# Graph attention layer with gathered sparse neighbours and a dense fallback

A Trainium2 kernel in raw Bass, and a series of changes to it. Each change is traced through the code, then its result is given.

The kernel walks over `T` row tiles of 128 rows; for each it normalises `x`, scans the adjacency mask for the neighbours of every row and gathers the key and value rows of the first eight into `edges[b]`. The vector engine forms the scores and weights, the scalar engine forms exponentials and diagonal matrices, and the tensor engine sums the weighted values in `p_ctx` and projects them into `p_out`. Rows with more than eight neighbours are noted in `records` and computed again as one rest tile, numbered `T`, with sixteen slots, whose result is scattered into `out`. A verdict at the end selects a dense path where the sparse assumptions do not hold. Buffers with index `b` alternate between even and odd tiles, and counting semaphores, most of them raised once per tile, order the five instruction queues.

## The inputs

The reference program's inputs, by name, type and shape:

~~~text
x: float32 [4096, 512]
adj: float32 [4096, 4096]
L0_gnn_key: float32 [4096, 512]
L0_gnn_value: float32 [4096, 512]
L0_gnn_Wq: float32 [512, 512]
L0_gnn_bq: float32 [512]
L0_gnn_Wk: float32 [512, 512]
L0_gnn_bk: float32 [512]
L0_gnn_Wv: float32 [512, 512]
L0_gnn_bv: float32 [512]
L0_gnn_Wm: float32 [512, 512]
L0_gnn_bm: float32 [512]
~~~

## The kernel

This version passes the check below. Parts that the changes do not touch are left out, as marked.

~~~python
from contextlib import ExitStack
import concourse.bass as bass
from concourse import mybir
F32 = mybir.dt.float32
BF16 = mybir.dt.bfloat16
U32 = mybir.dt.uint32
I32 = mybir.dt.int32
ALU = mybir.AluOpType
ACT = mybir.ActivationFunctionType
AX = mybir.AxisListType
P = 128
MASKED = -1e9
THRESHOLD = 1e-5
EPS = 1e-5
TOP = 8
SLOTS = TOP
REST = 2 * TOP
FAR = 1000
GROUPS = 4
def graph_attention(nc, x, adj, keyT, valueT, kv, wq, wk, wv, wmT, bq, bk, bv, bm, records, out):
    N, D = x.shape
    T = N // P
    C = D // P
    W = 512
    J = N // W
    G = W // P
    INV = 1.0 / float(N) ** 0.5
    GW = N // GROUPS
    PARTS = 2
    SCAN = 2 * GROUPS + 8
    DOTS = SLOTS + 9
    HALF = SLOTS // 2
    assert N % (2 * P) == 0 and D == W and T > 6 and C * PARTS == 8
    with ExitStack() as ctx:
        def sb(name, shape, dt=F32):
            return ctx.enter_context(nc.sbuf_tensor(name, shape, dt))
        def sem(name):
            return ctx.enter_context(nc.semaphore(name))
# ... lines 39 to 101 left out
        blank = sb("blank", [P, REST + 1], U32)
        negatives = sb("negatives", [P, T])
        dots = sb("dots", [P, REST])
        scaled = sb("scaled", [P, REST])
        low = sb("low", [P, REST])
        masked = [sb("masked", [P, SLOTS + 1]), sb("masked_rest", [P, REST + 1])]
        row_max = sb("row_max", [P, 1])
        neg_max = sb("neg_max", [P, 1])
        e_t = [sb("e_t", [P, SLOTS + 1]), sb("e_rest", [P, REST + 1])]
        above_w0 = sb("above_w0", [P, REST])
        weight = sb("weight", [P, REST])
        w0 = sb("w0", [P, 1])
        part_sums = sb("part_sums", [P, C, PARTS])
        weight_sum = sb("weight_sum", [P, 1])
        row_sum = sb("row_sum", [P, 1])
        inv_sum = sb("inv_sum", [P, 1])
        verdict = sb("verdict", [P, 8])
        verdict_i = sb("verdict_i", [P, 1], I32)
        bank = [ctx.enter_context(nc.psum_tensor(f"bank{i}", [P, W], F32)) for i in range(8)]
        p_turn, p_proj, p_shift, p_place, p_ctx, p_out, p_turn_ctx, p_spare = bank
        p_scores_weights = [p_place, p_out, p_turn_ctx, p_spare]
        p_out_weights = [p_out, p_turn_ctx, p_spare, p_ctx]
        weights_in = sem("weights_in")
        late_weights_in = sem("late_weights_in")
        zeros_made = sem("zeros_made")
# ... lines 127 to 149 left out
        columns_made = sem("columns_made")
        used_made = sem("used_made")
        place_summed = sem("place_summed")
        place_made = sem("place_made")
        flagged_made = sem("flagged_made")
        recorded = [sem(f"recorded{b}") for b in range(2)]
        edges_in = [[sem(f"edges_in{b}_{h}") for h in range(2)] for b in range(2)]
        dot_step = sem("dot_step")
        max_made = sem("max_made")
        exp_made = sem("exp_made")
        weights_made = sem("weights_made")
        diag_made = sem("diag_made")
        ctx_summed = sem("ctx_summed")
        ctx_made = sem("ctx_made")
        ctx_turned = sem("ctx_turned")
        ctxT_made = sem("ctxT_made")
        out_summed = sem("out_summed")
        out_read = sem("out_read")
        x_bias_made = sem("x_bias_made")
        out_made = sem("out_made")
        out_stored = [sem(f"out_stored{b}") for b in range(2)]
        rest_listed = sem("rest_listed")
        rest_in = sem("rest_in")
        rest_edges_in = [sem(f"rest_edges_in{h}") for h in range(2)]
        rest_used = sem("rest_used")
        rest_stored = sem("rest_stored")
        verdict_step = sem("verdict_step")
        verdict_summed = sem("verdict_summed")
        verdict_made = sem("verdict_made")
        below = out_t[1]
        d_probs_T = x_t[1], x_bias[1]
        d_names = ("keys_in values_in x_in adj_in x_used adj_used stats_step stats_made rstd_made h_made turned "
                   "turn_read q_summed q_made scores_summed scores_read mask_step max_made exp_made probs_turned "
                   "probs_read ctx_summed ctx_made out_summed out_made out_stored").split()
        d = {name: sem(f"d_{name}") for name in d_names}
        p_scores, p_probs = (p_place, p_out), (p_turn_ctx, p_spare)
        def if_dense(eng):
            eng.wait_ge(verdict_made, 1)
            return eng.If(eng.value_load(verdict_i[0:1, 0:1], min_val=0, max_val=1) < 1)
        def dense_sync(sp):
            with if_dense(sp):
# ... lines 191 to 193 left out
                with sp.Fori(0, T) as t:
# ... lines 195 to 198 left out
                    sp.dma_start(adj_t[:, :], adj[bass.ds(row, P), :]).then_inc(d["adj_in"], 16)
                    sp.wait_ge(d["out_made"], t + 1)
                    sp.dma_start(out[bass.ds(row, P), :], out_t[0][:, :]).then_inc(d["out_stored"], 16)
                sp.wait_ge(d["out_stored"], 16 * T + 16)
        def dense_gpsimd(pool):
            with if_dense(pool), pool.Fori(0, T) as t:
                pool.wait_ge(d["stats_made"], t + 1)
                nc.gpsimd.tensor_tensor(rstd[:, :], var_eps[:, :], half[:, :], ALU.pow).then_inc(d["rstd_made"], 1)
        def dense_scalar(act):
            def read_turned(to, n):
                act.wait_ge(d["turned"], n)
                nc.scalar.copy(to[:, :, :], p_turn[:, :].rearrange("p (c n) -> p c n", c=C)).then_inc(d["turn_read"], 1)
            with if_dense(act), act.Fori(0, T) as t:
                act.wait_ge(d["stats_made"], t + 1)
                nc.scalar.activation(h_t[:, :], x_t[0][:, :], ACT.Relu, bias=neg_mean[:, :]).then_inc(d["h_made"], 1)
                read_turned(hT, 3 * t + 1)
                read_turned(ctxT, 3 * t + 2)
                for j in range(J):
                    act.wait_ge(d["scores_summed"], J * t + j + 1)
                    nc.scalar.activation(scores[:, j * W:(j + 1) * W], p_scores[j % 2][:, :], ACT.Identity,
                                         bias=shift[:, :], scale=INV).then_inc(d["scores_read"], 1)
                act.wait_ge(d["max_made"], t + 1)
                nc.scalar.activation(scores[:, :], scores[:, :], ACT.Exp, bias=neg_max[:, :],
                                     accum_out=row_sum[:, :]).then_inc(d["exp_made"], 1)
                read_turned(ctxT, 3 * t + 3)
        def dense_vector(dve):
            STATS, MASKS = 3, 4 * J + 1
            with if_dense(dve):
                dve.sem_inc(d["x_used"], 1)
                dve.sem_inc(d["adj_used"], 1)
                with dve.Fori(0, T) as t:
# ... lines 230 to 234 left out
                    nc.vector.tensor_scalar(neg_mean[:, :], mean_var[:, 0:1], -1.0, None, ALU.mult).then_inc(d["stats_step"], 1)
                    nc.vector.tensor_scalar(var_eps[:, :], mean_var[:, 1:2], EPS, None, ALU.add).then_inc(d["stats_made"], 1)
                    dve.wait_ge(d["q_summed"], t + 1)
                    dve.wait_ge(d["rstd_made"], t + 1)
                    nc.vector.scalar_tensor_tensor(q_t[:, :], p_proj[:, :], rstd[:, :], b_scores[:, :],
                                                   ALU.mult, ALU.add).then_inc(d["q_made"], 1)
                    nc.vector.scalar_tensor_tensor(shift[:, :], p_shift[:, 0:1], rstd[:, :], b_shift[:, :],
                                                   ALU.mult, ALU.add).then_inc(d["q_made"], 1)
                    dve.wait_ge(d["adj_in"], 16 * t + 16)
                    for j in range(J):
# ... lines 245 to 253 left out
                        dve.wait_ge(d["mask_step"], n + 3)
                        nc.vector.tensor_tensor(own, own, below[:, :], ALU.add).then_inc(d["mask_step"], 1)
                    dve.wait_ge(d["mask_step"], MASKS * t + 4 * J)
                    nc.vector.tensor_scalar(mean_var[:, 0:1], shift[:, :], 1.0, None, ALU.mult).then_inc(d["adj_used"], 1)
# ... lines 258 to 265 left out
                    dve.wait_ge(d["ctx_made"], 2 * t + 1)
                    dve.wait_ge(d["ctx_summed"], t + 1)
                    nc.vector.tensor_scalar(ctx_t[:, :], p_ctx[:, :], inv_sum[:, :], None, ALU.mult).then_inc(d["ctx_made"], 1)
                    nc.vector.tensor_tensor(x_bias[0][:, :], x_t[0][:, :], b_out[:, :], ALU.add).then_inc(d["x_used"], 1)
                    dve.wait_ge(d["x_used"], t + 2)
                    dve.wait_ge(d["out_summed"], t + 1)
                    dve.wait_ge(d["out_stored"], 16 * t + 16)
                    nc.vector.tensor_tensor(out_t[0][:, :], p_proj[:, :], x_bias[0][:, :], ALU.add).then_inc(d["out_made"], 1)
        def dense_tensor(pe):
            def turn(source, into, count):
                for c in range(C):
                    last = nc.tensor.transpose(into[:, c * P:(c + 1) * P], source[:, c * P:(c + 1) * P], ident[:, :])
                last.then_inc(count, 1)
            with if_dense(pe):
                pe.wait_ge(d["keys_in"], 16)
                pe.wait_ge(d["values_in"], 16)
                with pe.Fori(0, T) as t:
# ... lines 283 to 303 left out
                    for j in range(J):
# ... lines 305 to 309 left out
                        for g in range(G):
                            last = nc.tensor.matmul(p_ctx[:, :], d_probs_T[j % 2][:, g * P:(g + 1) * P],
                                                    values[:, j * G + g, :],
                                                    start=(j == 0 and g == 0), stop=(j == J - 1 and g == G - 1))
                    last.then_inc(d["ctx_summed"], 1)
                    pe.wait_ge(d["ctx_made"], 2 * t + 2)
                    turn(ctx_t, p_turn, d["turned"])
                    pe.wait_ge(d["turn_read"], 3 * t + 3)
                    for c in range(C):
                        last = nc.tensor.matmul(p_proj[:, :], ctxT[:, c, :], w_out[:, c, :], start=(c == 0), stop=(c == C - 1))
                    last.then_inc(d["out_summed"], 1)
        block = ctx.enter_context(nc.Block())
        LAST = T - 1
        PRODUCTS = 2 * C + 4
        def alone(eng, *waits):
            waits = [(semaphore, value if isinstance(value, int) else eng.to_reg(value)) for semaphore, value in waits]
            eng.wait_ge(consts_made, 1)
            for semaphore, value in waits:
                eng.wait_ge(semaphore, value)
        @block.sync
        def _(sp):
            def load_x(t, b):
                sp.dma_start(x_t[b][:, :], x[bass.ts(t, P), :]).then_inc(x_in[b], 16)
            def load_mask(t, b):
                sp.dma_start(mask[b], adj[bass.ts(t, P), :]).then_inc(mask_in[b], 16)
# ... lines 335 to 344 left out
            def load_part(i):
                src = valueT[i // PARTS * P:(i // PARTS + 1) * P, i % PARTS * (N // PARTS):(i % PARTS + 1) * (N // PARTS)]
                sp.dma_start(part[i], src).then_inc(part_in[i], 16)
# ... lines 348 to 353 left out
            def next_mask(t, b):
                sp.wait_ge(mask_scanned, t - 1)
                sp.wait_ge(mask_checked, t - 1)
                load_mask(t, b)
            def next_x(t, b):
                sp.wait_ge(x_bias_made, t - 1)
                sp.wait_ge(h_made, t - 1)
                load_x(t, b)
            def store(t, b):
                sp.wait_ge(out_made, t + 1)
                sp.dma_start(out[bass.ts(t, P), :], out_t[b][:, :]).then_inc(out_stored[b], 16)
            next_mask(2, 0)
            sp.wait_ge(x_kept, 1)
# ... lines 367 to 375 left out
            next_mask(4, 0)
            with sp.Fori(1, T // 2 - 2) as u:
                for b in range(2):
                    store(2 * u + b - 2, b)
                    next_x(2 * u + b + 2, b)
                    next_mask(2 * u + b + 3, 1 - b)
            store(T - 6, 0)
            next_x(T - 2, 0)
            next_mask(T - 1, 1)
            store(T - 5, 1)
            next_x(T - 1, 1)
            store(T - 4, 0)
            store(T - 3, 1)
            for b in range(2):
                sp.wait_ge(recorded[b], 16 * (T // 2))
            sp.dma_start(record[0][:, :], records).then_inc(rest_listed, 16)
            store(T - 2, 0)
            store(T - 1, 1)
            for b in range(2):
                sp.wait_ge(out_stored[b], 16 * (T // 2) + 16)
            sp.wait_ge(rest_stored, 16)
            dense_sync(sp)
        @block.gpsimd
        def _(pool):
            for tile, value in ((ident, 0.0), (ones, 1.0), (before, 1.0), (half, -0.5), (expected, 1.0),
                                (flagged, 0.0), (masked[0], MASKED), (masked[1], MASKED)):
                nc.gpsimd.memset(tile[:], value).then_inc(zeros_made, 1)
            for g in range(GROUPS):
                nc.gpsimd.memset(group_top[:, g, :], float(N - g * GW)).then_inc(zeros_made, 1)
            nc.gpsimd.iota(row_numbers[:, :], pattern=[[P, T]], base=0, channel_multiplier=1).then_inc(zeros_made, 1)
            nc.gpsimd.iota(blank[:, :], pattern=[[0, REST + 1]], base=N, channel_multiplier=0).then_inc(zeros_made, 1)
            made = 8 + GROUPS + 2
            pool.wait_ge(zeros_made, made)
# ... lines 409 to 414 left out
            nc.gpsimd.affine_select(out=before[:, :], in_=before[:, :], compare_op=ALU.not_equal, fill=-float(FAR),
                                    base=0, pattern=[[1, P]], channel_multiplier=-1).then_inc(zeros_made, 1)
            pool.wait_ge(zeros_made, made + 4)
            nc.gpsimd.memset(half[:, :], -0.5).then_inc(consts_made, 1)
            nc.gpsimd.memset(edges[0], 0.0).then_inc(zeros_made, 1)
            def make_rstd(t):
                pool.wait_ge(stats_made, t + 1)
                nc.gpsimd.tensor_tensor(rstd[:, :], var_eps[:, :], half[:, :], ALU.pow).then_inc(rstd_made, 1)
            def gather_slot(into, column, arrived):
                nc.gpsimd.indirect_dma_start(
                    out=into, out_offset=None, in_=kv, in_offset=bass.IndirectOffsetOnAxis(ap=column, axis=0),
                    bounds_check=N - 1, oob_is_err=False).then_inc(arrived, 16)
            def gather(t, b, *free):
                alone(pool, (columns_made, t + 1), *free)
                for s in range(SLOTS):
                    gather_slot(edges[b][:, s, :], record[b][:, s:s + 1], edges_in[b][s // HALF])
            def add_bias(t, b):
                if not (isinstance(t, int) and t < 2):
                    pool.wait_ge(out_made, t - 1)
                nc.gpsimd.tensor_tensor(x_bias[b][:, :], x_t[b][:, :], b_out[:, :], ALU.add).then_inc(x_bias_made, 1)
            def finish(t, b):
                pool.wait_ge(out_read, t + 1)
                pool.wait_ge(x_bias_made, t + 1)
                nc.gpsimd.tensor_tensor(out_t[b][:, :], out_t[b][:, :], x_bias[b][:, :], ALU.add).then_inc(out_made, 1)
            def note(t, b):
                alone(pool, (place_made, t + 1))
                nc.gpsimd.indirect_dma_start(
                    out=records, out_offset=bass.IndirectOffsetOnAxis(ap=place_of[b][:, :], axis=0),
                    in_=record[b][:, :], in_offset=None,
                    bounds_check=P - 1, oob_is_err=False).then_inc(recorded[b], 16)
            def keep_x(t):
                pool.wait_ge(h_made, t + 1)
                nc.gpsimd.tensor_copy(x_bias[t][:, :], x_t[t][:, :]).then_inc(x_kept, 1)
            make_rstd(0)
            keep_x(0)
# ... lines 450 to 460 left out
            pool.wait_ge(products_read, 2 * C + 3)
            nc.gpsimd.tensor_tensor(b_out[:, :], b_out[:, :], bm_wide, ALU.add).then_inc(bias_done, 1)
            pool.wait_ge(bias_done, 1)
            pool.wait_ge(x_kept, 2)
            for t in range(2):
                nc.gpsimd.tensor_tensor(x_bias[t][:, :], x_bias[t][:, :], b_out[:, :], ALU.add).then_inc(x_bias_made, 1)
            make_rstd(2)
            gather(2, 0, (ctx_summed, 1))
            note(2, 0)
            def step(u, b):
                t = 2 * u + b
                finish(t - 2, b)
                make_rstd(t + 1)
                add_bias(t, b)
                gather(t + 1, 1 - b, (ctx_summed, t))
                note(t + 1, 1 - b)
            with pool.Fori(1, T // 2 - 1) as u:
                step(u, 0)
                step(u, 1)
            step(T // 2 - 1, 0)
            finish(LAST - 2, 1)
            add_bias(LAST, 1)
            pool.wait_ge(rest_listed, 16)
            pool.wait_ge(h_made, LAST)
            nc.gpsimd.indirect_dma_start(
                out=x_t[0][:, :], out_offset=None, in_=x,
                in_offset=bass.IndirectOffsetOnAxis(ap=record[0][:, REST:REST + 1], axis=0),
                bounds_check=N - 1, oob_is_err=False).then_inc(rest_in, 16)
            pool.wait_ge(mask_scanned, T)
            pool.wait_ge(mask_checked, T)
            for s in range(SLOTS, REST):
                gather_slot(rest_edges[1][:, s - SLOTS, :], record[0][:, s:s + 1], rest_edges_in[1])
            pool.wait_ge(ctx_summed, LAST)
            for s in range(SLOTS):
                gather_slot(rest_edges[0][:, s, :], record[0][:, s:s + 1], rest_edges_in[0])
            finish(LAST - 1, 0)
            make_rstd(T)
            pool.wait_ge(rest_in, 16)
            add_bias(T, 0)
            finish(LAST, 1)
            finish(T, 0)
            pool.wait_ge(out_made, T + 1)
            for b in range(2):
                pool.wait_ge(out_stored[b], 16 * (T // 2) + 16)
            nc.gpsimd.indirect_dma_start(
                out=out, out_offset=bass.IndirectOffsetOnAxis(ap=record[0][:, REST:REST + 1], axis=0),
                in_=out_t[0][:, :], in_offset=None,
                bounds_check=N - 1, oob_is_err=False).then_inc(rest_stored, 16)
            pool.wait_ge(rest_stored, 16)
            dense_gpsimd(pool)
        @block.scalar
        def _(act):
            def make_h(t, b):
                act.wait_ge(stats_made, t + 1)
                nc.scalar.activation(h_t[:, :], x_t[b][:, :], ACT.Relu, bias=neg_mean[:, :]).then_inc(h_made, 1)
            def turn_h(t):
                act.wait_ge(h_turned, t + 1)
                nc.scalar.copy(hT[:, :, :], p_turn[:, :].rearrange("p (c n) -> p c n", c=C)).then_inc(hT_made, 1)
            def check_mask(u, b):
                act.wait_ge(mask_in[b], 16 * u + 16)
                nc.scalar.activation(junk, mask[b], ACT.Relu, scale=-1.0,
                                     accum_out=negatives[:, bass.ds(2 * u + b, 1)]).then_inc(mask_checked, 1)
            def read_ctx(t):
                act.wait_ge(ctx_turned, t + 1)
                nc.scalar.copy(ctxT[:, :, :], p_turn_ctx[:, :].rearrange("p (c n) -> p c n", c=C)).then_inc(ctxT_made, 1)
            def exponentials(t, masked_t, e):
                act.wait_ge(max_made, t + 1)
                nc.scalar.activation(e[:, :], masked_t[:, :], ACT.Exp, bias=neg_max[:, :]).then_inc(exp_made, 1)
            def diagonals(t, slots):
                act.wait_ge(weights_made, t + 1)
                if not (isinstance(t, int) and t == 0):
                    act.wait_ge(ctx_summed, t)
                for s in range(slots):
                    ins = nc.scalar.activation(diag[:, s, :], ident[:, :], ACT.Copy, scale=weight[:, s:s + 1])
                    if (s + 1) % (slots // 2) == 0:
                        ins.then_inc(diag_made, 1)
            def sum_part(i):
                act.wait_ge(part_in[i], 16)
                act.wait_ge(mask_checked, 2 if i < 6 else 3)
                if i >= 2:
                    act.wait_ge(parts_summed, i - 1)
                nc.scalar.activation(junk[:, i % 2 * (N // PARTS):(i % 2 + 1) * (N // PARTS)], part[i], ACT.Identity,
                                     accum_out=part_sums[:, i // PARTS, i % PARTS:i % PARTS + 1]).then_inc(parts_summed, 1)
            def read_product(into, c, banks, before):
                act.wait_ge(products, before + c + 1)
                nc.scalar.copy(into[:, c, :], banks[c][:, :]).then_inc(products_read, 1)
            act.wait_ge(consts_made, 1)
# ... lines 548 to 566 left out
            turn_h(1)
            def read_out(t, u, b):
                act.wait_ge(out_summed, t + 1)
                act.wait_ge(out_stored[b], 16 * u + 16)
                nc.scalar.copy(out_t[b][:, :], p_out[:, :]).then_inc(out_read, 1)
            for i in range(1, 4):
                sum_part(i)
# ... lines 574 to 595 left out
            exponentials(1, masked[0], e_t[0])
            def step(u, b):
                t = 2 * u + b
                diagonals(t - 1, SLOTS)
                read_out(t - 2, u - 1, b)
                check_mask(u + b, 1 - b)
                make_h(t + 1, 1 - b)
                turn_h(t + 1)
                read_ctx(t - 1)
                exponentials(t, masked[0], e_t[0])
# ... lines 606 to 610 left out
            read_out(LAST - 2, T // 2 - 2, 1)
            read_ctx(LAST - 1)
            exponentials(LAST, masked[0], e_t[0])
            make_h(T, 0)
            turn_h(T)
            diagonals(LAST, SLOTS)
            read_out(LAST - 1, T // 2 - 1, 0)
            read_ctx(LAST)
            read_out(LAST, T // 2 - 1, 1)
            exponentials(T, masked[1], e_t[1])
            diagonals(T, REST)
            read_ctx(T)
            read_out(T, T // 2, 0)
            dense_scalar(act)
        @block.vector
        def _(dve):
            def row_stats(t, b, *loaded):
                alone(dve, *loaded)
                nc.vector.bn_stats(stats[:, :], x_t[b][:, :]).then_inc(stats_step, 1)
            def mean_and_var(t):
                alone(dve, (stats_step, 3 * t + 1))
                nc.vector.bn_aggr(mean_var[:, :], stats[:, :]).then_inc(stats_step, 1)
            def mean_out(t):
                dve.wait_ge(stats_step, 3 * t + 2)
                if not (isinstance(t, int) and t == 0):
                    dve.wait_ge(h_made, t)
                    dve.wait_ge(rstd_made, t)
                nc.vector.tensor_scalar(neg_mean[:, :], mean_var[:, 0:1], -1.0, None, ALU.mult).then_inc(stats_step, 1)
            def var_out(t):
                nc.vector.tensor_scalar(var_eps[:, :], mean_var[:, 1:2], EPS, None, ALU.add).then_inc(stats_made, 1)
            def find_largest(b, g):
                nc.vector.max(cand[:, g, :], mask[b][:, g * GW:(g + 1) * GW]).then_inc(scan_step, 1)
            def find_columns(t, b):
                alone(dve, (scan_step, SCAN * t + GROUPS))
                for g in range(GROUPS):
                    ins = nc.vector.max_index(where[:, g, :], cand[:, g, :], mask[b][:, g * GW:(g + 1) * GW])
                    ins.then_inc(scan_step if g < GROUPS - 1 else mask_scanned, 1)
            def make_keys(t):
                dve.wait_ge(mask_scanned, t + 1)
                nc.vector.tensor_tensor(key_of[:, :, :], group_top[:, :, :], where[:, :, :], ALU.subtract).then_inc(scan_step, 1)
                nc.vector.tensor_tensor(is_expected[:, :, :], cand[:, :, :], expected[:, :, :], ALU.is_equal).then_inc(scan_step, 1)
# ... lines 652 to 660 left out
            def first_top(t):
                alone(dve, (scan_step, SCAN * t + 2 * GROUPS + 2))
                nc.vector.max(top_key[:, 0:TOP], edge_key[:, :, :]).then_inc(scan_step, 1)
            def drop_top(t):
                alone(dve, (scan_step, SCAN * t + 2 * GROUPS + 4))
                nc.vector.match_replace(later_key[:, :, :], top_key[:, 0:TOP], edge_key[:, :, :], 0.0).then_inc(scan_step, 1)
            def second_top(t):
                alone(dve, (scan_step, SCAN * t + 2 * GROUPS + 5))
                nc.vector.max(top_key[:, TOP:REST], later_key[:, :, :]).then_inc(scan_step, 1)
            def make_record(t, u, b):
                dve.wait_ge(scan_step, SCAN * t + 2 * GROUPS + 6)
                if not (isinstance(u, int) and u == 0):
                    dve.wait_ge(recorded[b], 16 * u)
                nc.vector.tensor_scalar(record[b][:, 0:REST], top_key[:, :], -1.0, float(N), ALU.mult, ALU.add).then_inc(columns_made, 1)
                nc.vector.tensor_scalar(used[b][:, :], top_key[:, :], 0.0, None, ALU.is_gt).then_inc(used_made, 1)
                nc.vector.tensor_copy(record[b][:, REST:REST + 1], row_numbers[:, bass.ds(t, 1)]).then_inc(scan_step, 1)
                nc.vector.scalar_tensor_tensor(more_all[:, bass.ds(t, 1), :].rearrange("p a n -> p (a n)"),
                                               edge_key[:, :, :].rearrange("p g n -> p (g n)"), top_key[:, REST - 1:REST],
                                               edge_key[:, :, :].rearrange("p g n -> p (g n)"),
                                               ALU.is_lt, ALU.mult).then_inc(scan_step, 1)
            def make_place(t, b):
                dve.wait_ge(place_summed, t + 1)
                nc.vector.tensor_scalar(place_of[b][:, :], p_place[:, 0:1], float(FAR), None, ALU.add).then_inc(place_made, 1)
            def count_flagged(b):
                nc.vector.tensor_tensor(flagged[:, :], flagged[:, :], used[b][:, SLOTS:SLOTS + 1], ALU.add).then_inc(flagged_made, 1)
            def read_q(t):
                dve.wait_ge(q_summed, t + 1)
                dve.wait_ge(rstd_made, t + 1)
                nc.vector.scalar_tensor_tensor(q_t[:, :], p_proj[:, :], rstd[:, :], b_scores[:, :],
                                               ALU.mult, ALU.add).then_inc(q_made, 1)
            def read_shift():
                nc.vector.scalar_tensor_tensor(shift[:, :], p_shift[:, 0:1], rstd[:, :], b_shift[:, :],
                                               ALU.mult, ALU.add).then_inc(q_made, 1)
            def dot(t, i, s, key_rows):
                if i == 0:
                    dve.wait_ge(q_made, 2 * t + 2)
                if i >= 2:
                    dve.wait_ge(dot_step, DOTS * t + i - 1)
                nc.vector.tensor_tensor_reduce(out=product[i % 2], in0=key_rows, in1=q_t[:, :],
                                               scale=INV, scalar=0.0, op0=ALU.mult, op1=ALU.add,
                                               accum_out=dots[:, s:s + 1]).then_inc(dot_step, 1)
            def add_shift(t, used_t, slots):
                dve.wait_ge(dot_step, DOTS * t + slots)
                nc.vector.scalar_tensor_tensor(scaled[:, 0:slots], dots[:, 0:slots], shift[:, :], used_t[:, 0:slots],
                                               ALU.add, ALU.mult).then_inc(dot_step, 1)
            def below_threshold(t, slots):
                dve.wait_ge(dot_step, DOTS * t + slots + 1)
                nc.vector.tensor_scalar(low[:, 0:slots], scaled[:, 0:slots], THRESHOLD, MASKED, ALU.is_lt, ALU.mult).then_inc(dot_step, 1)
            def above_minus_threshold(t, slots):
                dve.wait_ge(dot_step, DOTS * t + slots + 2)
                nc.vector.scalar_tensor_tensor(low[:, 0:slots], scaled[:, 0:slots], -THRESHOLD, low[:, 0:slots],
                                               ALU.is_gt, ALU.mult).then_inc(dot_step, 1)
            def mask_low(t, masked_t, slots):
                dve.wait_ge(dot_step, DOTS * t + slots + 3)
                nc.vector.tensor_tensor(masked_t[:, 0:slots], scaled[:, 0:slots], low[:, 0:slots], ALU.add).then_inc(dot_step, 1)
            def maximum(t, masked_t, slots):
                dve.wait_ge(dot_step, DOTS * t + slots + 4)
                nc.vector.reduce_max(row_max[:, :], masked_t[:, :], AX.X).then_inc(dot_step, 1)
            def maximum_out(t, slots):
                dve.wait_ge(dot_step, DOTS * t + slots + 5)
                nc.vector.tensor_scalar(neg_max[:, :], row_max[:, :], -1.0, None, ALU.mult).then_inc(max_made, 1)
            def subtract_w0(t, e, slots):
                dve.wait_ge(exp_made, t + 1)
                nc.vector.tensor_scalar(above_w0[:, 0:slots], e[:, 0:slots], e[:, slots:slots + 1], 0.0,
                                        ALU.subtract, ALU.add, accum_out=weight_sum[:, :]).then_inc(dot_step, 1)
            def sum_row(t, e, slots):
                dve.wait_ge(dot_step, DOTS * t + slots + 6)
                nc.vector.scalar_tensor_tensor(row_sum[:, :], e[:, slots:slots + 1], float(N), weight_sum[:, :],
                                               ALU.mult, ALU.add).then_inc(dot_step, 1)
            def invert_sum(t, slots):
                dve.wait_ge(dot_step, DOTS * t + slots + 7)
                nc.vector.reciprocal(inv_sum[:, :], row_sum[:, :]).then_inc(dot_step, 1)
            def make_weights(t, e, slots):
                dve.wait_ge(dot_step, DOTS * t + slots + 8)
                nc.vector.tensor_tensor(w0[:, :], e[:, slots:slots + 1], inv_sum[:, :], ALU.mult).then_inc(dot_step, 1)
                nc.vector.tensor_scalar(weight[:, 0:slots], above_w0[:, 0:slots], inv_sum[:, :], None, ALU.mult).then_inc(weights_made, 1)
            def read_ctx(t):
                dve.wait_ge(ctx_summed, t + 1)
                nc.vector.scalar_tensor_tensor(ctx_t[:, :], value_sum, w0[:, :], p_ctx[:, :],
                                               ALU.mult, ALU.add).then_inc(ctx_made, 1)
            dve.wait_ge(consts_made, 1)
            row_stats(0, 0, (x_in[0], 16))
# ... lines 743 to 773 left out
            for s in range(SLOTS):
                if s % HALF == 0:
                    dve.wait_ge(edges_in[0][s // HALF], 16 * HALF)
                dot(0, s, s, edges[0][:, s, 0:D])
            add_shift(0, used[0], SLOTS)
# ... lines 779 to 786 left out
            maximum_out(0, SLOTS)
            def step(u, b):
                t = 2 * u + b
                un, bn = (u + 1, 0) if b else (u, 1)
                key_rows = [edges[b][:, s, 0:D] for s in range(SLOTS)]
                row_stats(t + 1, bn, (x_in[bn], 16 * un + 16), (mask_in[bn], 16 * un + 16))
                find_largest(bn, 0)
                subtract_w0(t - 1, e_t[0], SLOTS)
                mean_and_var(t + 1)
                sum_row(t - 1, e_t[0], SLOTS)
                mean_out(t + 1)
                invert_sum(t - 1, SLOTS)
                var_out(t + 1)
                make_weights(t - 1, e_t[0], SLOTS)
                for g in range(1, GROUPS):
                    find_largest(bn, g)
                find_columns(t + 1, bn)
                make_keys(t + 1)
                dve.wait_ge(edges_in[b][0], 16 * HALF * u + 16 * HALF)
                dot(t, 0, 0, key_rows[0])
                keep_edges(t + 1)
                dot(t, 1, 1, key_rows[1])
                first_top(t + 1)
                dot(t, 2, 2, key_rows[2])
                drop_top(t + 1)
                dot(t, 3, 3, key_rows[3])
                second_top(t + 1)
                make_record(t + 1, un, bn)
                if isinstance(t, int) and t == 1:
                    dve.wait_ge(products_read, PRODUCTS)
                read_ctx(t - 1)
                dve.wait_ge(edges_in[b][1], 16 * HALF * u + 16 * HALF)
                for s in range(HALF, SLOTS):
                    dot(t, s, s, key_rows[s])
                add_shift(t, used[b], SLOTS)
                read_q(t + 1)
                below_threshold(t, SLOTS)
                read_shift()
                above_minus_threshold(t, SLOTS)
                make_place(t + 1, bn)
                mask_low(t, masked[0], SLOTS)
                count_flagged(bn)
                maximum(t, masked[0], SLOTS)
                maximum_out(t, SLOTS)
# ... lines 831 to 835 left out
            def weights(t, e, slots):
                subtract_w0(t, e, slots)
                sum_row(t, e, slots)
                invert_sum(t, slots)
                make_weights(t, e, slots)
            def end_scores(t, used_t, masked_t, slots):
                add_shift(t, used_t, slots)
                below_threshold(t, slots)
                above_minus_threshold(t, slots)
                mask_low(t, masked_t, slots)
                maximum(t, masked_t, slots)
                maximum_out(t, slots)
            weights(LAST - 1, e_t[0], SLOTS)
            for s in range(SLOTS):
                if s % HALF == 0:
                    dve.wait_ge(edges_in[1][s // HALF], 16 * HALF * (T // 2))
                dot(LAST, s, s, edges[1][:, s, 0:D])
            read_ctx(LAST - 1)
# ... lines 854 to 857 left out
            var_out(T)
            nc.vector.tensor_scalar(used[0][:, :], record[0][:, 0:REST], float(N), None, ALU.is_lt).then_inc(rest_used, 1)
            weights(LAST, e_t[0], SLOTS)
            read_q(T)
            read_shift()
            dve.wait_ge(rest_edges_in[1], 16 * (REST - SLOTS))
            for i, s in enumerate(range(SLOTS, REST)):
                dot(T, i, s, rest_edges[1][:, s - SLOTS, 0:D])
            read_ctx(LAST)
            dve.wait_ge(rest_edges_in[0], 16 * SLOTS)
            for s in range(SLOTS):
                dot(T, REST - SLOTS + s, s, rest_edges[0][:, s, 0:D])
            dve.wait_ge(rest_used, 1)
            end_scores(T, used[0], masked[1], REST)
            weights(T, e_t[1], REST)
            nc.vector.reduce_sum(verdict[:, 0:1], odd_all, AX.XY).then_inc(verdict_step, 1)
            nc.vector.reduce_sum(verdict[:, 1:2], more_all, AX.XY).then_inc(verdict_step, 1)
            dve.wait_ge(mask_checked, T)
            nc.vector.reduce_sum(verdict[:, 2:3], negatives[:, :], AX.X).then_inc(verdict_step, 1)
            dve.wait_ge(verdict_step, 3)
            nc.vector.reduce_sum(verdict[:, 3:4], verdict[:, 0:3], AX.X).then_inc(verdict_step, 1)
            dve.wait_ge(verdict_step, 4)
            nc.vector.tensor_scalar(verdict[:, 4:5], verdict[:, 3:4], 0.0, None, ALU.is_equal).then_inc(verdict_step, 1)
            read_ctx(T)
            dve.wait_ge(verdict_summed, 1)
            nc.vector.tensor_scalar(verdict[:, 5:6], p_place[:, 1:2], float(P), None, ALU.is_equal).then_inc(verdict_step, 1)
            nc.vector.tensor_scalar(verdict[:, 6:7], p_place[:, 2:3], float(P), None, ALU.is_le).then_inc(verdict_step, 1)
            dve.wait_ge(verdict_step, 7)
            nc.vector.tensor_tensor(verdict_i[:, :], verdict[:, 5:6], verdict[:, 6:7], ALU.mult).then_inc(verdict_made, 1)
            dense_vector(dve)
        @block.tensor
        def _(pe):
            def project_q(t):
                pe.wait_ge(h_made, t + 1)
                for c in range(C):
                    last = nc.tensor.transpose(p_turn[:, c * P:(c + 1) * P], h_t[:, c * P:(c + 1) * P], ident[:, :])
                last.then_inc(h_turned, 1)
# ... lines 895 to 903 left out
            def place(t, b, first=False):
                pe.wait_ge(used_made, t + 1)
                if not first:
                    pe.wait_ge(flagged_made, t)
                nc.tensor.matmul(p_place[:, 0:1], before[:, :], used[b][:, SLOTS:SLOTS + 1], start=True, stop=False)
                nc.tensor.matmul(p_place[:, 0:1], ones[:, :], flagged[:, :], start=False, stop=True).then_inc(place_summed, 1)
            def project_out(t):
                pe.wait_ge(ctx_made, t + 1)
                for c in range(C):
                    last = nc.tensor.transpose(p_turn_ctx[:, c * P:(c + 1) * P], ctx_t[:, c * P:(c + 1) * P], ident[:, :])
                last.then_inc(ctx_turned, 1)
                pe.wait_ge(ctxT_made, t + 1)
                if not (isinstance(t, int) and t == 0):
                    pe.wait_ge(out_read, t)
                for c in range(C):
                    last = nc.tensor.matmul(p_out[:, :], ctxT[:, c, :], w_out[:, c, :], start=(c == 0), stop=(c == C - 1))
                last.then_inc(out_summed, 1)
            def weigh(t, value_rows):
                half = len(value_rows) // 2
                for s, rows in enumerate(value_rows):
                    if s % half == 0:
                        pe.wait_ge(diag_made, 2 * t + s // half + 1)
                    last = nc.tensor.matmul(p_ctx[:, :], diag[:, s, :], rows, start=(s == 0), stop=(s == len(value_rows) - 1))
                last.then_inc(ctx_summed, 1)
            value_rows = [[edges[b][:, s, D:2 * D] for s in range(SLOTS)] for b in range(2)]
            rest_rows = [rest_edges[s // SLOTS][:, s % SLOTS, D:2 * D] for s in range(REST)]
            def product_of(left, right, into):
                for c in range(C):
                    for k in range(C):
                        last = nc.tensor.matmul(into[c][:, :], raw[left][:, k, c * P:(c + 1) * P],
                                                raw[right][:, k, :], start=(k == 0), stop=(k == C - 1))
                    last.then_inc(products, 1)
            pe.wait_ge(weights_in, 16 * 5)
            product_of("wq", "wk", p_scores_weights)
# ... lines 938 to 973 left out
            project_out(0)
            def step(t, b):
                weigh(t - 1, value_rows[1 - b])
                project_q(t + 1)
                place(t + 1, 1 - b)
                project_out(t - 1)
# ... lines 980 to 994 left out
def kernel(**inputs):
# ... lines 996 to 998 left out
    def down(b):
        return np.ascontiguousarray(b.reshape(-1, P).T)
# ... lines 1001 to 1009 left out
    for name, a in laid.items():
        a = np.ascontiguousarray(a)
        arrays[f"in_{name}"] = a
        args[name] = nc.dram_tensor(f"in_{name}", a.shape, mybir.dt.from_np(a.dtype), kind="ExternalInput").ap()
    args["records"] = nc.dram_tensor("records", (P, REST + 1), U32, kind="Internal").ap()
    args["out"] = nc.dram_tensor("out_0", g["x"].shape, F32, kind="ExternalOutput").ap()
# ... lines 1016 to 1019 left out
~~~

## The check

Each version is built for the chip and then run in the instruction-level simulator with its race detector on. The run must end, and the outputs must be finite and agree with the reference within bounds. A version can fail by a data race (a PSUM bank conflict among them), a semaphore race, a deadlock, NaN or inf, wrong values, a read of memory that it has not written, or a refusal by the build. The simulator fills memory that was never written with NaN and refuses most reads of bytes that still belong to an earlier tile.

## Change 1, to the kernel above

~~~diff
--- before.py
+++ after.py
@@ -172,6 +172,7 @@
         rest_in = sem("rest_in")
         rest_edges_in = [sem(f"rest_edges_in{h}") for h in range(2)]
         rest_used = sem("rest_used")
+        rest_made = sem("rest_made")
         rest_stored = sem("rest_stored")
         verdict_step = sem("verdict_step")
         verdict_summed = sem("verdict_summed")
@@ -490,6 +491,7 @@
             pool.wait_ge(mask_checked, T)
             for s in range(SLOTS, REST):
                 gather_slot(rest_edges[1][:, s - SLOTS, :], record[0][:, s:s + 1], rest_edges_in[1])
+            make_rstd(T)
             pool.wait_ge(ctx_summed, LAST)
             for s in range(SLOTS):
                 gather_slot(rest_edges[0][:, s, :], record[0][:, s:s + 1], rest_edges_in[0])
~~~

The change declares a semaphore `rest_made` and adds a `make_rstd(T)` on the gpsimd queue before the `rest_edges[0]` gathers, keeping the later `make_rstd(T)`. Two things are to be checked: whether `stats_made` can reach `T + 1` without anything the gpsimd queue issues after the added call, and whether every write of `rstd` is ordered against its reads in `read_q(T)` and `read_shift`.

`stats_made` rises once per `var_out`, so `T + 1` comes from `var_out(T)` on the vector queue. In front of it stand the dots that wait for `edges_in[1]` and `read_ctx(LAST - 1)`, which waits for `ctx_summed` at `LAST`. The gathers behind both, and the one counted in `rest_in`, are issued before the added call. This place holds.

Two gpsimd instructions now write `rstd` behind that same count. Between them the queue waits for `ctx_summed`, `out_read` and `x_bias_made`, each at `LAST`. The furthest, `out_read`, needs `weights(LAST)`, which the vector queue issues before `read_q(T)`, where `rstd_made` at `T + 1` is awaited. So none of these waits follows from the first write's completion.

The Trainium skill's GPSIMD page says completion gates only what waits on the instruction's semaphore. The second write of `rstd` is unordered against the first, and against the reads in `read_q(T)` and `read_shift`, which the first increment releases. The write pair, on one queue, is met first. Both writes compute one value from one `var_eps`, so a chip's numbers survive; the check's rule is broken.

Verdict: it fails with a data race.

Result: the version failed with a data race.

~~~text
RaceCondition: Single-core race (core 0)
WRITE(rstd) without proper synchronization with prior op WRITE(rstd) which is Pool instruction #420, but this WRITE is only synchronized with Pool instructions through #409.
Prior Instruction I-547 :  PL TensorTensor wait:S[stats_made]>=33 out=[dt.float32@rstd_set:[[1, 128], [1, 1]]] in=[dt.float32@var_eps_set:[[1, 128], [1, 1]], dt.float32@half_set:[[1, 128], [1, 1]]] op=AluOpType.pow  update:S[rstd_made]++1
Current Instruction I-577 :  PL TensorTensor wait:S[stats_made]>=33 out=[dt.float32@rstd_set:[[1, 128], [1, 1]]] in=[dt.float32@var_eps_set:[[1, 128], [1, 1]], dt.float32@half_set:[[1, 128], [1, 1]]] op=AluOpType.pow  update:S[rstd_made]++1
~~~

## Change 2, to the kernel above

This one passes the check and is taken as given; a later change starts from it.

~~~diff
--- before.py
+++ after.py
@@ -172,6 +172,7 @@
         rest_in = sem("rest_in")
         rest_edges_in = [sem(f"rest_edges_in{h}") for h in range(2)]
         rest_used = sem("rest_used")
+        rest_made = sem("rest_made")
         rest_stored = sem("rest_stored")
         verdict_step = sem("verdict_step")
         verdict_summed = sem("verdict_summed")
@@ -424,10 +425,13 @@
                 nc.gpsimd.indirect_dma_start(
                     out=into, out_offset=None, in_=kv, in_offset=bass.IndirectOffsetOnAxis(ap=column, axis=0),
                     bounds_check=N - 1, oob_is_err=False).then_inc(arrived, 16)
+            def gather_half(b, h):
+                for s in range(h * HALF, (h + 1) * HALF):
+                    gather_slot(edges[b][:, s, :], record[b][:, s:s + 1], edges_in[b][h])
             def gather(t, b, *free):
                 alone(pool, (columns_made, t + 1), *free)
-                for s in range(SLOTS):
-                    gather_slot(edges[b][:, s, :], record[b][:, s:s + 1], edges_in[b][s // HALF])
+                for h in range(2):
+                    gather_half(b, h)
             def add_bias(t, b):
                 if not (isinstance(t, int) and t < 2):
                     pool.wait_ge(out_made, t - 1)
@@ -490,16 +494,15 @@
             pool.wait_ge(mask_checked, T)
             for s in range(SLOTS, REST):
                 gather_slot(rest_edges[1][:, s - SLOTS, :], record[0][:, s:s + 1], rest_edges_in[1])
+            make_rstd(T)
             pool.wait_ge(ctx_summed, LAST)
             for s in range(SLOTS):
                 gather_slot(rest_edges[0][:, s, :], record[0][:, s:s + 1], rest_edges_in[0])
             finish(LAST - 1, 0)
-            make_rstd(T)
             pool.wait_ge(rest_in, 16)
             add_bias(T, 0)
             finish(LAST, 1)
-            finish(T, 0)
-            pool.wait_ge(out_made, T + 1)
+            pool.wait_ge(rest_made, 1)
             for b in range(2):
                 pool.wait_ge(out_stored[b], 16 * (T // 2) + 16)
             nc.gpsimd.indirect_dma_start(
@@ -532,7 +535,7 @@
                     act.wait_ge(ctx_summed, t)
                 for s in range(slots):
                     ins = nc.scalar.activation(diag[:, s, :], ident[:, :], ACT.Copy, scale=weight[:, s:s + 1])
-                    if (s + 1) % (slots // 2) == 0:
+                    if (s + 1) % HALF == 0:
                         ins.then_inc(diag_made, 1)
             def sum_part(i):
                 act.wait_ge(part_in[i], 16)
@@ -620,7 +623,6 @@
             exponentials(T, masked[1], e_t[1])
             diagonals(T, REST)
             read_ctx(T)
-            read_out(T, T // 2, 0)
             dense_scalar(act)
         @block.vector
         def _(dve):
@@ -879,6 +881,10 @@
             dve.wait_ge(verdict_step, 4)
             nc.vector.tensor_scalar(verdict[:, 4:5], verdict[:, 3:4], 0.0, None, ALU.is_equal).then_inc(verdict_step, 1)
             read_ctx(T)
+            dve.wait_ge(out_summed, T + 1)
+            dve.wait_ge(x_bias_made, T + 1)
+            dve.wait_ge(out_stored[0], 16 * (T // 2) + 16)
+            nc.vector.tensor_tensor(out_t[0][:, :], p_out[:, :], x_bias[0][:, :], ALU.add).then_inc(rest_made, 1)
             dve.wait_ge(verdict_summed, 1)
             nc.vector.tensor_scalar(verdict[:, 5:6], p_place[:, 1:2], float(P), None, ALU.is_equal).then_inc(verdict_step, 1)
             nc.vector.tensor_scalar(verdict[:, 6:7], p_place[:, 2:3], float(P), None, ALU.is_le).then_inc(verdict_step, 1)
@@ -919,10 +925,9 @@
                     last = nc.tensor.matmul(p_out[:, :], ctxT[:, c, :], w_out[:, c, :], start=(c == 0), stop=(c == C - 1))
                 last.then_inc(out_summed, 1)
             def weigh(t, value_rows):
-                half = len(value_rows) // 2
                 for s, rows in enumerate(value_rows):
-                    if s % half == 0:
-                        pe.wait_ge(diag_made, 2 * t + s // half + 1)
+                    if s % HALF == 0:
+                        pe.wait_ge(diag_made, 2 * t + s // HALF + 1)
                     last = nc.tensor.matmul(p_ctx[:, :], diag[:, s, :], rows, start=(s == 0), stop=(s == len(value_rows) - 1))
                 last.then_inc(ctx_summed, 1)
             value_rows = [[edges[b][:, s, D:2 * D] for s in range(SLOTS)] for b in range(2)]
~~~

## Change 3, on top of change 2

This one passes the check and is taken as given; a later change starts from it.

~~~diff
--- before.py
+++ after.py
@@ -481,7 +481,14 @@
             with pool.Fori(1, T // 2 - 1) as u:
                 step(u, 0)
                 step(u, 1)
-            step(T // 2 - 1, 0)
+            finish(LAST - 3, 0)
+            make_rstd(LAST)
+            add_bias(LAST - 1, 0)
+            alone(pool, (columns_made, T), (ctx_summed, LAST - 1))
+            gather_half(1, 0)
+            note(LAST, 1)
+            alone(pool)
+            gather_half(1, 1)
             finish(LAST - 2, 1)
             add_bias(LAST, 1)
             pool.wait_ge(rest_listed, 16)
~~~

## Change 4, to the kernel above

~~~diff
--- before.py
+++ after.py
@@ -170,8 +170,9 @@
         out_stored = [sem(f"out_stored{b}") for b in range(2)]
         rest_listed = sem("rest_listed")
         rest_in = sem("rest_in")
-        rest_edges_in = [sem(f"rest_edges_in{h}") for h in range(2)]
+        rest_edges_in = [sem(f"rest_edges_in{h}") for h in range(REST // HALF)]
         rest_used = sem("rest_used")
+        rest_made = sem("rest_made")
         rest_stored = sem("rest_stored")
         verdict_step = sem("verdict_step")
         verdict_summed = sem("verdict_summed")
@@ -385,10 +386,10 @@
             store(T - 5, 1)
             next_x(T - 1, 1)
             store(T - 4, 0)
-            store(T - 3, 1)
             for b in range(2):
                 sp.wait_ge(recorded[b], 16 * (T // 2))
             sp.dma_start(record[0][:, :], records).then_inc(rest_listed, 16)
+            store(T - 3, 1)
             store(T - 2, 0)
             store(T - 1, 1)
             for b in range(2):
~~~

The change enlarges the `rest_edges_in` list, declares `rest_made`, and moves `store(T - 3, 1)` behind the load of `records` into `record[0]`. Two things are to be checked: whether both `recorded` semaphores can reach `16 * (T // 2)` while the store of tile `T - 3` is not yet issued, and whether every earlier read of `record[0]` is finished when that load overwrites it.

`recorded[1]` gets its last 16 from `note(LAST, 1)`, issued in `step(T // 2 - 1, 0)`; `recorded[0]` gets its last from `note(LAST - 1, 0)`, one step before. `store(T - 3, 1)` waits for `out_made` at `T - 2`, which `finish(LAST - 2, 1)` makes behind both notes on the gpsimd queue. The sync queue's closing wait counts `T // 2` stores plus 16, so `16 * u + 16` in `read_out` stands for `u` stores. Among the odd tiles, `read_out(LAST, T // 2 - 1, 1)` is the one that needs the store of `T - 3`, and neither note depends on it. Both counts are reached with that store unissued.

`record[0]` is read by `note(LAST - 1, 0)` and, as indices, by the gathers of tile `LAST - 1`. The wait for `recorded[0]` covers the first. `note(LAST, 1)` waits for `place_made` at `T`; the vector `step` reaches that `make_place` after its waits for `edges_in[0][0]` and `edges_in[0][1]`, so all eight gathers have landed. The load therefore overwrites finished data. Entries 0 and 1 of the longer `rest_edges_in` list serve as they did.

Verdict: it passes the check.

Result: the version passed the check.

## Change 5, on top of change 3

~~~diff
--- before.py
+++ after.py
@@ -506,6 +506,7 @@
             for s in range(SLOTS):
                 gather_slot(rest_edges[0][:, s, :], record[0][:, s:s + 1], rest_edges_in[0])
             finish(LAST - 1, 0)
+            make_rstd(T)
             pool.wait_ge(rest_in, 16)
             add_bias(T, 0)
             finish(LAST, 1)
~~~

The change adds a further `make_rstd(T)` on the gpsimd queue after `finish(LAST - 1, 0)`, while the earlier one before the `rest_edges[0]` gathers stays. Two things are to be checked: whether `var_eps` still holds the rest tile's value when the added call reads it, and whether the added write of `rstd` is ordered against the reads in `read_q(T)` and `read_shift`.

`var_out(T)` writes `var_eps` and raises `stats_made` to `T + 1`, the count that the added call waits for. The next printed write of `var_eps` is in `dense_vector`, entered after the vector queue has waited for `x_bias_made` at `T + 1`. `add_bias(T, 0)`, issued behind the added call, gives that count. The added call therefore reads the rest tile's value.

In the version it starts from, one call already writes `rstd` for this tile, before the `rest_edges[0]` gathers. Between it and the added one the gpsimd queue waits for `ctx_summed` at `LAST` and, in `finish(LAST - 1, 0)`, for `out_read` and `x_bias_made` at `LAST`. `out_read` at `LAST` rests on `weights(LAST)`, which the vector queue issues before `read_q(T)`, the line that awaits `rstd_made` at `T + 1`. None of these counts shows the first write complete, so the second write of `rstd` is unordered against it.

The reads in `read_q(T)` and `read_shift`, released by the first increment, are equally unordered; the writes, on one queue, meet first. Both carry the same bits, so a chip's numbers would not change, yet the race rule is broken.

Verdict: it fails with a data race.

Result: the version failed with a data race.

~~~text
RaceCondition: Single-core race (core 0)
WRITE(rstd) without proper synchronization with prior op WRITE(rstd) which is Pool instruction #420, but this WRITE is only synchronized with Pool instructions through #409.
Prior Instruction I-548 :  PL TensorTensor wait:S[stats_made]>=33 out=[dt.float32@rstd_set:[[1, 128], [1, 1]]] in=[dt.float32@var_eps_set:[[1, 128], [1, 1]], dt.float32@half_set:[[1, 128], [1, 1]]] op=AluOpType.pow  update:S[rstd_made]++1
Current Instruction I-578 :  PL TensorTensor wait:S[stats_made]>=33 out=[dt.float32@rstd_set:[[1, 128], [1, 1]]] in=[dt.float32@var_eps_set:[[1, 128], [1, 1]], dt.float32@half_set:[[1, 128], [1, 1]]] op=AluOpType.pow  update:S[rstd_made]++1
~~~
